# A change to a kernel

A Trainium2 kernel in raw Bass. Each change is traced through the code before it is run; then its result is given, and at the end why.

## The inputs

From the reference program:

~~~python
kernel_name = 'mk_adaln_ffn_d1_seqx_r2_1dd338'
~~~

The reference program's inputs, by name, type and shape:

~~~text
x: float32 [4, 1024, 512]
cond_512: float32 [4, 256]
L0_cond_W: float32 [1536, 512]
L0_cond_b: float32 [512]
L0_ffn_w1: float32 [2048, 512]
L0_ffn_b1: float32 [2048]
L0_ffn_w2: float32 [512, 2048]
L0_ffn_b2: float32 [512]
~~~

## The kernel

This version passes the check below. Parts that the changes do not touch are left out, as marked.

~~~python
from contextlib import ExitStack
import concourse.bass as bass
from concourse import mybir
ALU = mybir.AluOpType
ACT = mybir.ActivationFunctionType
AX = mybir.AxisListType
F32 = mybir.dt.float32
F32R = mybir.dt.float32r
BF16 = mybir.dt.bfloat16
I32 = mybir.dt.int32
I16 = mybir.dt.int16
I8 = mybir.dt.int8
U8 = mybir.dt.uint8
P = 128
TB = 512
EPS = 1e-8
LOWEST = -3.0e38
INT_EDGE = 2.0 ** 31
BANKS = 8
def adaln_quantized_ffn(nc, x, cond, cond_w, cond_b, w1, b1, w2, b2, out):
    B, S, D = x.shape
    C = cond.shape[1]
    F = w1.shape[0]
    T = B * S
    NB = T // TB
    KD = D // P
    FT = F // P
    TJ = TB // P
    KC = 2 * KD
    CK = C // P
    SLOTS = NB // 2
    FQ = FT // 4
    WC = 4 * D
    HB = FT * TB
    assert S == 2 * TB and D == TB and F == WC and NB == 2 * B == 2 * KD and NB % 4 == 0
    x_blocks = x.rearrange("b s d -> (b s) d").rearrange("(n p j) d -> n p (j d)", p=P, j=TJ)
    out_blocks = out.rearrange("b s d -> (b s) d").rearrange("(n p j) d -> n p (j d)", p=P, j=TJ)
# ... lines 38 to 40 left out
    spill = nc.dram_tensor("hidden_spill", [SLOTS, P, HB], F32, kind="Internal").ap()
    with ExitStack() as ctx:
        def sb(name, shape, dt=F32, stack=ctx):
            return stack.enter_context(nc.sbuf_tensor(name, shape, dt))
        def sem(name):
            return ctx.enter_context(nc.semaphore(name))
        ident = sb("ident", [P, P])
        ident_bf = sb("ident_bf", [P, P], BF16)
        ones_row = sb("ones_row", [1, P])
# ... lines 50 to 54 left out
        raw_max = sb("raw_max", [P, NB * KD])
        bias1 = sb("bias1", [P, KD, B])
        bias1_inv = sb("bias1_inv", [P, KD, B])
        top1 = sb("top1", [P, B, KD])
        col = sb("col", [P, 1])
        peak = sb("peak", [1, 2])
        s_in = sb("s_in", [P, 1])
        s_in_inv = sb("s_in_inv", [P, 1])
        wmax = sb("wmax", [P, 2, 4])
# ... lines 64 to 72 left out
        htop = sb("htop", [P, FT])
        s_h = sb("s_h", [P, 1])
        s_h_inv = sb("s_h_inv", [P, 1])
        s_quant = sb("s_quant", [P, FT])
        s2_b = sb("s2_b", [P, D])
        b2_b = sb("b2_b", [P, D])
        steps = sb("steps", [P, 2, 4, TB], I16)
        w1_t = sb("w1_t", [P, KD, F], BF16)
        w2_t = sb("w2_t", [P, FT, D], BF16)
        pool_r = sb("pool_r", [P, NB * 1024])
        pool_q = sb("pool_q", [P, 2 * WC])
        with ExitStack() as first:
            x_in = sb("x_in", [P, 2, TJ, D], F32, first)
            x_hi = sb("x_hi", [P, 2, KD, TB], F32R, first)
            x_lo = sb("x_lo", [P, 2, KD, TB], F32R, first)
            cw_hi = sb("cw_hi", [P, KD, D], F32R, first)
            cw_lo = sb("cw_lo", [P, KD, D], F32R, first)
        hidden = sb("hidden", [P, SLOTS * HB])
        raw = hidden[:, 2 * HB:4 * HB]
        cw_in = pool_r[:, 0:KD * D].rearrange("p (k o) -> p k o", k=KD)
# ... lines 93 to 99 left out
        act_q = pool_r[:, :].bitcast(BF16)
        x_res = pool_r
        w_in = pool_q[:, :].rearrange("p (b c) -> p b c", b=2)
        hid_q = [w1_t[:, :, :].rearrange("p k f -> p (k f)").rearrange("p (f t) -> p f t", t=TB),
                 pool_q[:, :].bitcast(BF16).rearrange("p (f t) -> p f t", t=TB)]
        b2_tmp = steps[:, 1, 0:2, :].bitcast(F32).rearrange("p a b -> p (a b)")
        steps_u8 = steps[:, :, :, :].bitcast(U8).rearrange("p a b t -> p (a b t)")
        bank = [ctx.enter_context(nc.psum_tensor(f"bank{i}", [P, 512], F32)) for i in range(BANKS)]
        XT = bank[0:4]
        REL = bank[4:6]
        WT = [bank[6][:, :].bitcast(BF16), bank[7][:, :].bitcast(BF16)]
        x_landed = [sem("x_landed0"), sem("x_landed1")]
        cw_landed = [sem(f"cw_landed{k}") for k in range(KD)]
        rest_landed = sem("rest_landed")
        rows_landed = sem("rows_landed")
# ... lines 115 to 118 left out
        dve_step = sem("dve_step")
        cols_turned = sem("cols_turned")
        cols_ready = sem("cols_ready")
        cw_hi_ready = sem("cw_hi_ready")
        cw_lo_ready = sem("cw_lo_ready")
        x_turned = sem("x_turned")
        hi_ready = sem("hi_ready")
        lo_ready = sem("lo_ready")
        rel_done = sem("rel_done")
        rel_taken = sem("rel_taken")
# ... lines 129 to 136 left out
        top_ready = sem("top_ready")
        top_turned = sem("top_turned")
        peak_ready = sem("peak_ready")
        peak_spread = sem("peak_spread")
        s_in_ready = sem("s_in_ready")
        act_steps_ready = sem("act_steps_ready")
        act_q_ready = sem("act_q_ready")
        sw2_spread = sem("sw2_spread")
        sw2_copied = sem("sw2_copied")
        h_done = sem("h_done")
        h_taken = sem("h_taken")
        spilled = [sem("spilled0"), sem("spilled1")]
        reloaded = [sem("reloaded0"), sem("reloaded1")]
        xres_landed = [sem("xres_landed0"), sem("xres_landed1")]
        s_quant_ready = sem("s_quant_ready")
        steps_ready = sem("steps_ready")
        hid_ready = sem("hid_ready")
        y_done = sem("y_done")
        y_taken = sem("y_taken")
        sums_ready = sem("sums_ready")
        stored = [sem("stored0"), sem("stored1")]
        block = ctx.enter_context(nc.Block())
        @block.sync
        def _(sp):
            def load_x(n, par):
                sp.dma_start(x_in[:, par, :, :].rearrange("p j d -> p (j d)"),
                             x_blocks[bass.ds(n, 1), :, :].rearrange("a p c -> (a p) c")
                             ).then_inc(x_landed[par], 16)
            def load_w(chunks, n, par):
                dst = w_in[:, par, :]
                src = chunks[bass.ds(n, 1)]
                if chunks is w1_chunks:
                    dst = dst.rearrange("p (j d) -> p j d", j=4)
                    src = src.rearrange("a p j d -> (a p) j d")
                else:
                    src = src.rearrange("a p f -> (a p) f")
                sp.dma_start(dst, src).then_inc(w_landed[par], 16)
            for par in range(2):
                sp.sem_inc(spilled[par], 16)
                sp.sem_inc(reloaded[par], 16)
            load_x(0, 0)
            for k in range(KD):
                sp.dma_start(cw_in[:, k, :], cw_rows[:, k, :]).then_inc(cw_landed[k], 16)
            load_x(1, 1)
# ... lines 181 to 211 left out
            def reload(n, it, par):
                sp.wait_ge(reloaded[par], 16 + 16 * FQ * it)
                for q in range(FQ):
                    sp.wait_ge(hid_ready, 2 + FQ * n + q + 1)
                    sp.dma_start(
                        hidden[:, bass.ds(n * HB + q * 4 * TB, 4 * TB)],
                        spill[bass.ds(n, 1), :, q * 4 * TB:(q + 1) * 4 * TB].rearrange("a p c -> (a p) c")
                    ).then_inc(reloaded[par], 16)
            def store(n, slot, blk, par):
                sp.wait_ge(y_taken, 2 + n + 1)
                sp.dma_start(out_blocks[bass.ds(blk, 1), :, :].rearrange("a p c -> (a p) c"),
                             x_res[:, bass.ds(slot * WC, WC)]).then_inc(stored[par], 16)
# ... lines 224 to 234 left out
            for n in range(SLOTS - 1):
                store(n + SLOTS, n, n, n % 2)
            n = SLOTS - 1
            for j in range(TJ):
                sp.wait_ge(y_taken, 2 + NB - 1 + j + 1)
                sp.dma_start(out_blocks[n, :, j * D:(j + 1) * D],
                             x_res[:, n * WC + j * D:n * WC + (j + 1) * D]).then_inc(stored[1], 16)
            sp.wait_ge(stored[0], 16 * SLOTS)
            sp.wait_ge(stored[1], 16 * (SLOTS - 1 + TJ))
        @block.gpsimd
        def _(pool):
            pool.memset(ident[:, :], 0.0).then_inc(zeroed, 1)
            pool.memset(ident_bf[:, :], 0.0).then_inc(zeroed, 1)
            pool.wait_ge(zeroed, 2)
            for m in (ident, ident_bf):
                pool.affine_select(out=m[:, :], in_=m[:, :], compare_op=ALU.not_equal, fill=1.0, base=0,
                                   pattern=[[-1, P]], channel_multiplier=1).then_inc(ident_ready, 1)
            for k in range(KD):
                pool.wait_ge(cw_landed[k], 16)
                pool.tensor_copy(cw_hi[:, k, :], cw_in[:, k, :]).then_inc(cw_hi_ready, 1)
        @block.tensor
        def _(pe):
            pe.sem_inc(w_turned, 1)
            pe.wait_ge(ident_ready, 2)
            def turn_x(n, it, par, bank_used):
                pe.wait_ge(x_landed[par], 16 * (it + 1))
                for k in range(KD):
                    if bank_used:
                        pe.wait_ge(lo_ready, KD * (n - 1) + k + 1)
                    for j in range(TJ):
                        mm = pe.transpose(XT[k][:, j * P:(j + 1) * P], x_in[:, par, j, k * P:(k + 1) * P],
                                          ident[:, :])
                    mm.then_inc(x_turned, 1)
            def relation(n, par, ot):
                pe.wait_ge(rel_taken, KD * n + ot + 1)
                for k in range(KD):
                    if ot == 0:
                        pe.wait_ge(lo_ready, KD * n + k + 1)
                    for m, (w, v) in enumerate(((cw_hi, x_hi), (cw_hi, x_lo), (cw_lo, x_hi))):
                        mm = pe.matmul(REL[ot % 2][:, :], w[:, k, ot * P:(ot + 1) * P], v[:, par, k, :],
                                       start=(k == 0 and m == 0), stop=(k == KD - 1 and m == 2))
                mm.then_inc(rel_done, 1)
            def turn_w(n, half):
                if half == 0:
                    pe.wait_ge(w_bf_ready, 1 + n + 1)
                pe.wait_ge(w_taken, 1 + 2 * n + half)
                for t in range(8):
                    c = (8 * half + t) * P
                    mm = pe.transpose(WT[half][:, t * P:(t + 1) * P], w_bf[:, c:c + P], ident_bf[:, :])
                mm.then_inc(w_turned, 1)
            turn_x(0, 0, 0, False)
            pe.wait_ge(rows_landed, 48)
            turned = bank[7]
            for k in range(CK):
# ... lines 289 to 292 left out
            with pe.Fori(0, NB // 2 - 1) as it:
                for par in range(2):
                    n = 2 * it + par
                    turn_x(n + 1, it + par, 1 - par, True)
                    for ot in range(KD):
                        relation(n, par, ot)
                    for half in range(2):
                        turn_w(n, half)
            n = NB - 2
            turn_x(n + 1, NB // 2 - 1, 1, True)
            for ot in range(KD):
                relation(n, 0, ot)
            for half in range(2):
                turn_w(n, half)
# ... lines 307 to 313 left out
                                   start=(k == 0), stop=(k == KC - 1))
            mm.then_inc(bias_done, 1)
            n = NB - 1
            for ot in range(KD):
                relation(n, 1, ot)
            for half in range(2):
                turn_w(n, half)
            def spread_peak(count):
                pe.wait_ge(top_ready, count)
                pe.transpose(XT[0][0:1, 0:P], col[:, :], ident[:, :]).then_inc(top_turned, 1)
                pe.wait_ge(peak_ready, count)
                pe.matmul(XT[1][:, 0:1], ones_row[:, :], peak[:, 1:2], start=True, stop=True
                          ).then_inc(peak_spread, 1)
            pe.wait_ge(sw_ready, NB)
            pe.wait_ge(lo_ready, KD * NB)
            for k in range(KD):
                mm = pe.matmul(XT[2][:, k * P:(k + 1) * P], sw2[:, k:k + 1].to_broadcast([P, P]),
                               ident[:, :], start=True, stop=True)
            mm.then_inc(sw2_spread, 1)
            spread_peak(1)
            pe.wait_ge(w_taken, 2 + 2 * NB)
            pe.wait_ge(sw2_copied, 1)
            for rnd in range(2):
                with pe.Fori(0, SLOTS) as slot:
                    n = rnd * SLOTS + slot
                    pe.wait_ge(act_q_ready, 1 + n + 1)
                    for ft in range(FT):
                        pe.wait_ge(h_taken, FT * n + ft + 1)
                        for k in range(KD):
                            mm = pe.matmul(bank[ft % BANKS][:, :], w1_t[:, k, ft * P:(ft + 1) * P],
                                           act_q[:, bass.ds(n * (KD * TB) + k * TB, TB)],
                                           start=(k == 0), stop=(k == KD - 1))
                        mm.then_inc(h_done, 1)
            spread_peak(2)
            pe.sem_inc(y_done, 1)
            def product2(n, par, tiles):
                for ft in range(FT):
                    if ft % 4 == 0:
                        pe.wait_ge(hid_ready, 2 + FQ * n + ft // 4 + 1)
                    for j in tiles:
                        mm = pe.matmul(bank[TJ * par + j][:, :], hid_q[par][:, ft, j * P:(j + 1) * P],
                                       w2_t[:, ft, :], start=(ft == 0), stop=(ft == FT - 1))
                mm.then_inc(y_done, 1)
            with pe.Fori(0, NB // 2 - 1) as it:
                for par in range(2):
                    pe.wait_ge(y_taken, 2 * it + par + 1)
                    product2(2 * it + par, par, range(TJ))
            pe.wait_ge(y_taken, NB - 2 + 1)
            product2(NB - 2, 0, range(TJ))
            pe.wait_ge(y_taken, NB - 1 + 1)
            for j in range(TJ):
                product2(NB - 1, 1, [j])
        @block.scalar
        def _(act):
            def take_hi(n, par):
                for k in range(KD):
                    act.wait_ge(x_turned, KD * n + k + 1)
                    act.activation(x_hi[:, par, k, :], XT[k][:, :], ACT.Copy,
                                   accum_out=xsum[:, bass.ds(n * KD + k, 1)]).then_inc(hi_ready, 1)
            def quantize_w(n, par, w2_rows):
                act.wait_ge(winv_ready, n + 1)
                act.wait_ge(w_bf_ready, 1 + n)
                for j in range(4):
                    act.activation(w_steps[:, j * D:(j + 1) * D], w_in[:, par, j * D:(j + 1) * D], ACT.Copy,
                                   scale=winv[:, par, 0 if w2_rows else j:1 if w2_rows else j + 1]).then_inc(w_steps_ready, 1)
            def take_w1(n, half):
                act.wait_ge(w_turned, 1 + 2 * n + half + 1)
                for j in range(2):
                    ft = 4 * n + 2 * half + j
                    ins = act.activation(
                        w1_t[:, :, bass.ds(ft * P, P)],
                        WT[half][:, j * KD * P:(j + 1) * KD * P].rearrange("p (k f) -> p k f", k=KD), ACT.Copy)
                ins.then_inc(w_taken, 1)
            def take_w2(n, half):
                act.wait_ge(w_turned, 1 + 2 * n + half + 1)
                act.activation(w2_t[:, 8 * half:8 * half + 8, bass.ds((n - KD) * P, P)],
                               WT[half][:, :].rearrange("p (f d) -> p f d", f=8), ACT.Copy
                               ).then_inc(w_taken, 1)
            act.dma_start(cond_rows, cond.rearrange("b (k p) -> b k p", p=P)).then_inc(rows_landed, 16)
            act.dma_start(condb_rows, cond_b.rearrange("(k p) -> k p", p=P)).then_inc(rows_landed, 16)
            act.dma_start(b1_rows, b1.rearrange("(k p) -> k p", p=P)).then_inc(rows_landed, 16)
            act.sem_inc(w_taken, 2)
            act.sem_inc(act_q_ready, 1)
            act.sem_inc(act_steps_ready, SLOTS + 1)
            take_hi(0, 0)
            with act.Fori(0, KD // 2) as it:
                for par in range(2):
                    n = 2 * it + par
# ... lines 402 to 415 left out
            def quantize_act(n, b):
                act.wait_ge(act_q_ready, 1 + n)
                for k in range(KD):
                    ins = act.activation(act_steps[:, k * TB:(k + 1) * TB],
                                         raw[:, bass.ds((n * KD + k) * TB, TB)], ACT.Identity,
                                         scale=s_in_inv[:, 0:1], bias=bias1_inv[:, k, bass.ds(b, 1)])
                ins.then_inc(act_steps_ready, 1)
                act.wait_ge(act_steps_ready, SLOTS + 1 + n + 1)
                act.activation(act_q[:, bass.ds(n * (KD * TB), KD * TB)], act_steps, ACT.Copy
                               ).then_inc(act_q_ready, 1)
# ... lines 426 to 429 left out
            def quantize_hidden(n, slot, q):
                act.wait_ge(hid_ready, FQ * n + q + 1)
                for f in range(4):
                    ft = 4 * q + f
                    ins = act.activation(steps[:, q % 2, f, :], hidden[:, bass.ds(slot * HB + ft * TB, TB)],
                                         ACT.Copy, scale=s_quant[:, ft:ft + 1])
                ins.then_inc(steps_ready, 1)
# ... lines 437 to 452 left out
        def _(dve):
            done = [0]
            def step(ins):
                done[0] += 1
                ins.then_inc(dve_step, 1)
                dve.wait_ge(dve_step, done[0])
            def take_lo(n, par, chunks=range(KD)):
                for k in chunks:
                    dve.wait_ge(hi_ready, KD * n + k + 1)
                    dve.tensor_tensor(x_lo[:, par, k, :], XT[k][:, :], x_hi[:, par, k, :].bitcast(F32),
                                      ALU.subtract).then_inc(lo_ready, 1)
            def take_relation(n, ot):
                dve.wait_ge(rel_done, KD * n + ot + 1)
                dve.tensor_scalar(raw[:, bass.ds((n * KD + ot) * TB, TB)], REL[ot % 2][:, :], 1.0, None,
                                  ALU.mult, ALU.max, accum_out=raw_max[:, bass.ds(n * KD + ot, 1)]
                                  ).then_inc(rel_taken, 1)
            def scale_w(n, it, par, w2_rows):
                base = done[0] + 2 * n
                cols = 1 if w2_rows else 4
                dve.wait_ge(w_landed[par], 16 * (it + 1))
                dve.tensor_reduce(wmax[:, par, 0:cols], w_in[:, par, :].rearrange("p (j d) -> p j d", j=cols),
                                  AX.X, ALU.max, apply_absolute_value=True).then_inc(dve_step, 1)
                dve.wait_ge(dve_step, base + 1)
                dve.tensor_scalar(wmax[:, par, 0:cols], wmax[:, par, 0:cols], EPS, 1.0 / 127.0, ALU.max, ALU.mult
                                  ).then_inc(dve_step, 1)
                dve.wait_ge(dve_step, base + 2)
                dve.tensor_copy(sw2[:, bass.ds(n - KD, 1)] if w2_rows else sw1[:, bass.ds(4 * n, 4)],
                                wmax[:, par, 0:cols]).then_inc(sw_ready, 1)
                dve.reciprocal(winv[:, par, 0:cols], wmax[:, par, 0:cols]).then_inc(winv_ready, 1)
            def cast_w(n):
                dve.wait_ge(w_steps_ready, 4 * (n + 1))
                dve.wait_ge(w_turned, 1 + 2 * n)
                dve.tensor_copy(w_bf, w_steps).then_inc(w_bf_ready, 1)
            step(dve.memset(ones_row[:, :], 1.0))
            step(dve.memset(hmax[:, :], LOWEST))
            dve.sem_inc(rel_taken, 2)
            dve.sem_inc(w_bf_ready, 1)
            for k in range(KD):
                dve.wait_ge(cw_landed[k], 16)
                dve.wait_ge(cw_hi_ready, k + 1)
                dve.tensor_tensor(cw_lo[:, k, :], cw_in[:, k, :], cw_hi[:, k, :].bitcast(F32), ALU.subtract
                                  ).then_inc(cw_lo_ready, 1)
                take_lo(0, 0, [k])
            dve.wait_ge(cols_turned, 1)
            step(dve.tensor_copy(cond_t[:, :, :], bank[7][:, 0:CK * B].rearrange("p (k b) -> p k b", k=CK)))
            step(dve.tensor_copy(condb_col[:, :], bank[7][:, 64:64 + KD]))
            dve.tensor_copy(b1_col[:, :], bank[7][:, 128:128 + FT]).then_inc(cols_ready, 1)
            def phase1_block(n, it, par, w2_rows, last):
                if not last:
                    take_lo(n + 1, 1 - par)
                take_relation(n, 0)
                scale_w(n, it, par, w2_rows)
                take_relation(n, 1)
                take_relation(n, 2)
                cast_w(n)
                if last:
                    done[0] += 2 * NB
                    dve.wait_ge(bias_done, 1)
                    for k in range(KD):
                        ins = dve.tensor_scalar(bias1[:, k, :], XT[0][:, k * B:(k + 1) * B],
                                                condb_col[:, k:k + 1], None, ALU.add)
                    step(ins)
                take_relation(n, 3)
            with dve.Fori(0, KD // 2) as it:
                for par in range(2):
                    phase1_block(2 * it + par, it, par, False, False)
            for n in range(KD, NB - 1):
# ... lines 520 to 524 left out
            dve.tensor_scalar(mean_t[:, :, :], mean_t[:, :, :], 1.0 / S, None, ALU.mult
                              ).then_inc(mean_ready, 1)
            phase1_block(NB - 1, NB // 2 - 1, 1, True, True)
            by_batch = raw_max[:, :].rearrange("p (b h k) -> p h b k", h=2, k=KD)
            dve.wait_ge(rel_taken, 2 + NB * KD)
            step(dve.tensor_tensor(top1[:, :, :], by_batch[:, 0], by_batch[:, 1], ALU.max))
            step(dve.tensor_tensor(top1[:, :, :], top1[:, :, :], bias1[:, :, :].rearrange("p k b -> p b k"),
                                   ALU.add))
            def scale_of(tops, axis, count, scale, inverse):
                dve.tensor_reduce(col[:, :], tops, axis, ALU.max).then_inc(top_ready, 1)
                dve.wait_ge(top_turned, count)
                step(dve.tensor_reduce(peak[:, 0:1], XT[0][0:1, 0:P], AX.X, ALU.max))
                dve.tensor_scalar(peak[:, 1:2], peak[:, 0:1], EPS, 1.0 / 255.0, ALU.max, ALU.mult
                                  ).then_inc(peak_ready, 1)
                dve.wait_ge(peak_spread, count)
                step(dve.tensor_copy(scale[:, :], XT[1][:, 0:1]))
                step(dve.reciprocal(inverse[:, :], scale[:, :]))
            scale_of(top1[:, :, :], AX.XY, 1, s_in, s_in_inv)
            dve.tensor_scalar(bias1_inv[:, :, :], bias1[:, :, :], s_in_inv[:, 0:1], None, ALU.mult
                              ).then_inc(s_in_ready, 1)
            for k in range(KD):
                ins = dve.tensor_scalar(steps[:, 1, k, :], raw[:, k * TB:(k + 1) * TB], bias1[:, k, 0:1],
                                        s_in_inv[:, 0:1], ALU.add, ALU.mult)
            ins.then_inc(act_steps_ready, 1)
            dve.wait_ge(act_steps_ready, SLOTS + 1 + 1)
            dve.tensor_scalar(act_q[:, 0:KD * TB], steps[:, 1, :, :].rearrange("p k t -> p (k t)"), 0.0, 255.0,
                              ALU.max, ALU.min).then_inc(act_q_ready, 1)
            def rounded(value, as_int, kept):
                step(dve.tensor_copy(as_int, value))
                step(dve.tensor_scalar(kept, value, -INT_EDGE, INT_EDGE, ALU.max, ALU.min))
                step(dve.tensor_tensor(value, value, kept, ALU.subtract))
                step(dve.tensor_tensor(value, value, as_int, ALU.add))
# ... lines 557 to 561 left out
            def take_h(n, slot, spill_wait):
                if spill_wait is None:
                    dve.wait_ge(act_steps_ready, 1 + SLOTS * slot)
                else:
                    dve.wait_ge(*spill_wait)
                dve.wait_ge(h_taken, BANKS + FT * n)
                for ft in range(FT):
                    dve.wait_ge(h_done, FT * n + ft + 1)
                    dve.tensor_scalar(hidden[:, bass.ds(slot * HB + ft * TB, TB)], bank[ft % BANKS][:, :],
                                      qb1[:, ft:ft + 1], hmax[:, ft:ft + 1], ALU.add, ALU.max,
                                      accum_out=hmax[:, ft:ft + 1]).then_inc(h_taken, 1)
# ... lines 573 to 581 left out
                    take_h(SLOTS + slot, slot, (spilled[par], 16 + 16 * FQ * (it + 1)))
            dve.wait_ge(h_taken, BANKS + FT * NB)
            step(dve.tensor_tensor(htop[:, :], hmax[:, :], s1[:, :], ALU.mult))
            scale_of(htop[:, :], AX.X, 2, s_h, s_h_inv)
            dve.sem_inc(hid_ready, 2)
            dve.tensor_scalar(s_quant[:, :], s1[:, :], s_h_inv[:, 0:1], None, ALU.mult
                              ).then_inc(s_quant_ready, 1)
            dve.wait_ge(s_quant_ready, 1)
            def cast_hidden(n, q, par, first=False):
                dve.wait_ge(steps_ready, FQ * n + q + 1)
                if q == 0 and not first:
                    dve.wait_ge(y_done, n)
                dve.tensor_scalar(hid_q[par][:, 4 * q:4 * q + 4, :], steps[:, q % 2, :, :], 0.0, 255.0,
                                  ALU.max, ALU.min).then_inc(hid_ready, 1)
            def finish_last():
                n = NB - 1
                xs = [x_res[:, (SLOTS - 1) * WC + j * D:(SLOTS - 1) * WC + (j + 1) * D] for j in range(TJ)]
                dve.wait_ge(xres_landed[1], 16 * SLOTS)
                for j in range(TJ):
                    dve.tensor_tensor(xs[j], xs[j], b2_b[:, :], ALU.add).then_inc(sums_ready, 1)
                for j in range(TJ):
                    y = bank[TJ + j][:, :]
                    dve.wait_ge(y_done, n + 2 + j)
                    dve.tensor_tensor(y, y, s2_b[:, :], ALU.mult).then_inc(sums_ready, 1)
                    dve.wait_ge(sums_ready, 2 * TJ * n + TJ + j + 1)
                    dve.tensor_tensor(xs[j], xs[j], y, ALU.add).then_inc(y_taken, 1)
            def finish(n, par, slot, landed):
                xs = [x_res[:, bass.ds(slot * WC + j * D, D)] for j in range(TJ)]
                ys = [bank[TJ * par + j][:, :] for j in range(TJ)]
                dve.wait_ge(xres_landed[par], landed)
                for j in range(TJ):
                    dve.tensor_tensor(xs[j], xs[j], b2_b[:, :], ALU.add).then_inc(sums_ready, 1)
                dve.wait_ge(y_done, n + 2)
                for j in range(TJ):
                    dve.tensor_tensor(ys[j], ys[j], s2_b[:, :], ALU.mult).then_inc(sums_ready, 1)
                for j in range(TJ):
                    dve.wait_ge(sums_ready, 2 * TJ * n + TJ + j + 1)
                    ins = dve.tensor_tensor(xs[j], xs[j], ys[j], ALU.add)
                ins.then_inc(y_taken, 1)
            dve.sem_inc(y_taken, 1)
            for f in range(4):
                ins = dve.tensor_scalar(steps[:, 0, f, :], hidden[:, f * TB:(f + 1) * TB], s_quant[:, f:f + 1],
                                        None, ALU.mult)
            step(ins)
            cast_hidden(0, 0, 0, first=True)
            step(dve.tensor_scalar(s2_b[:, :], s2_b[:, :], s_h[:, 0:1], None, ALU.mult))
            step(dve.tensor_scalar(b2_b[:, :], b2_b[:, :], s_h_inv[:, 0:1], None, ALU.mult))
            cast_hidden(0, 1, 0, first=True)
            rounded(b2_b[:, :], bank[4][:, :].bitcast(I32), bank[5][:, :])
            cast_hidden(0, 2, 0, first=True)
            step(dve.tensor_tensor(b2_b[:, :], b2_b[:, :], s2_b[:, :], ALU.mult))
            dve.sem_inc(y_taken, 1)
            cast_hidden(0, 3, 0, first=True)
            with dve.Fori(0, SLOTS // 2) as it:
                for par in range(2):
                    n = 2 * it + par
# ... lines 638 to 647 left out
_INS = ['x', 'cond_512', 'L0_cond_W', 'L0_cond_b', 'L0_ffn_w1', 'L0_ffn_b1', 'L0_ffn_w2', 'L0_ffn_b2']
def kernel(**inputs):
# ... lines 650 to 655 left out
    for name in _INS:
        a = _np.ascontiguousarray(inputs[name])
        arrays[f"in_{name}_dram"] = a
        args.append(nc.dram_tensor(f"in_{name}_dram", a.shape, _mybir.dt.from_np(a.dtype), kind="ExternalInput").ap())
    shape = inputs['x'].shape
    args.append(nc.dram_tensor("out_dram", shape, _mybir.dt.float32, kind="ExternalOutput").ap())
# ... lines 662 to 665 left out
~~~

## The check

Each version is built for the chip and then run in the instruction-level simulator with its race detector on. The run must end, and the outputs must be finite and agree with the reference within bounds. A version can fail by a data race, a semaphore race, a deadlock, NaN or inf, wrong values, a read of memory that it has not written, or a refusal by the build. The simulator fills memory that was never written with NaN and refuses most reads of bytes that still belong to an earlier tile.

## Change 1, to the kernel above

~~~diff
--- before.py
+++ after.py
@@ -57,7 +57,7 @@
         bias1_inv = sb("bias1_inv", [P, KD, B])
         top1 = sb("top1", [P, B, KD])
         col = sb("col", [P, 1])
-        peak = sb("peak", [1, 2])
+        peak = sb("peak", [1, 1])
         s_in = sb("s_in", [P, 1])
         s_in_inv = sb("s_in_inv", [P, 1])
         wmax = sb("wmax", [P, 2, 4])
@@ -108,6 +108,7 @@
         XT = bank[0:4]
         REL = bank[4:6]
         WT = [bank[6][:, :].bitcast(BF16), bank[7][:, :].bitcast(BF16)]
+        x0_landed = sem("x0_landed")
         x_landed = [sem("x_landed0"), sem("x_landed1")]
         cw_landed = [sem(f"cw_landed{k}") for k in range(KD)]
         rest_landed = sem("rest_landed")
@@ -140,6 +141,7 @@
         peak_spread = sem("peak_spread")
         s_in_ready = sem("s_in_ready")
         act_steps_ready = sem("act_steps_ready")
+        first_act_ready = sem("first_act_ready")
         act_q_ready = sem("act_q_ready")
         sw2_spread = sem("sw2_spread")
         sw2_copied = sem("sw2_copied")
@@ -150,11 +152,14 @@
         xres_landed = [sem("xres_landed0"), sem("xres_landed1")]
         s_quant_ready = sem("s_quant_ready")
         steps_ready = sem("steps_ready")
+        first_hid_ready = sem("first_hid_ready")
         hid_ready = sem("hid_ready")
         y_done = sem("y_done")
         y_taken = sem("y_taken")
         sums_ready = sem("sums_ready")
         stored = [sem("stored0"), sem("stored1")]
+        last_pieces = [(j, bank[TJ + j], slice(0, D)) for j in range(TJ - 1)]
+        last_pieces += [(TJ - 1, bank[BANKS - 1], slice(0, D // 2)), (TJ - 1, bank[0], slice(D // 2, D))]
         block = ctx.enter_context(nc.Block())
         @block.sync
         def _(sp):
@@ -174,7 +179,10 @@
             for par in range(2):
                 sp.sem_inc(spilled[par], 16)
                 sp.sem_inc(reloaded[par], 16)
-            load_x(0, 0)
+            for h, landed in enumerate((x0_landed, x_landed[0])):
+                half = slice(h * TJ // 2, (h + 1) * TJ // 2)
+                sp.dma_start(x_in[:, 0, half, :].rearrange("p j d -> p (j d)"),
+                             x_blocks[0, :, half.start * D:half.stop * D]).then_inc(landed, 16)
             for k in range(KD):
                 sp.dma_start(cw_in[:, k, :], cw_rows[:, k, :]).then_inc(cw_landed[k], 16)
             load_x(1, 1)
@@ -235,12 +243,13 @@
             for n in range(SLOTS - 1):
                 store(n + SLOTS, n, n, n % 2)
             n = SLOTS - 1
-            for j in range(TJ):
-                sp.wait_ge(y_taken, 2 + NB - 1 + j + 1)
-                sp.dma_start(out_blocks[n, :, j * D:(j + 1) * D],
-                             x_res[:, n * WC + j * D:n * WC + (j + 1) * D]).then_inc(stored[1], 16)
+            for i, (j, _, cols) in enumerate(last_pieces):
+                sp.wait_ge(y_taken, 2 + NB - 1 + i + 1)
+                sp.dma_start(out_blocks[n, :, j * D + cols.start:j * D + cols.stop],
+                             x_res[:, n * WC + j * D + cols.start:n * WC + j * D + cols.stop]
+                             ).then_inc(stored[1], 16)
             sp.wait_ge(stored[0], 16 * SLOTS)
-            sp.wait_ge(stored[1], 16 * (SLOTS - 1 + TJ))
+            sp.wait_ge(stored[1], 16 * (SLOTS - 1 + len(last_pieces)))
         @block.gpsimd
         def _(pool):
             pool.memset(ident[:, :], 0.0).then_inc(zeroed, 1)
@@ -249,18 +258,14 @@
             for m in (ident, ident_bf):
                 pool.affine_select(out=m[:, :], in_=m[:, :], compare_op=ALU.not_equal, fill=1.0, base=0,
                                    pattern=[[-1, P]], channel_multiplier=1).then_inc(ident_ready, 1)
-            for k in range(KD):
-                pool.wait_ge(cw_landed[k], 16)
-                pool.tensor_copy(cw_hi[:, k, :], cw_in[:, k, :]).then_inc(cw_hi_ready, 1)
         @block.tensor
         def _(pe):
             pe.sem_inc(w_turned, 1)
             pe.wait_ge(ident_ready, 2)
-            def turn_x(n, it, par, bank_used):
+            def turn_x(n, it, par):
                 pe.wait_ge(x_landed[par], 16 * (it + 1))
                 for k in range(KD):
-                    if bank_used:
-                        pe.wait_ge(lo_ready, KD * (n - 1) + k + 1)
+                    pe.wait_ge(lo_ready, KD * (n - 1) + k + 1)
                     for j in range(TJ):
                         mm = pe.transpose(XT[k][:, j * P:(j + 1) * P], x_in[:, par, j, k * P:(k + 1) * P],
                                           ident[:, :])
@@ -270,6 +275,7 @@
                 for k in range(KD):
                     if ot == 0:
                         pe.wait_ge(lo_ready, KD * n + k + 1)
+                        pe.wait_ge(cw_lo_ready, k + 1)
                     for m, (w, v) in enumerate(((cw_hi, x_hi), (cw_hi, x_lo), (cw_lo, x_hi))):
                         mm = pe.matmul(REL[ot % 2][:, :], w[:, k, ot * P:(ot + 1) * P], v[:, par, k, :],
                                        start=(k == 0 and m == 0), stop=(k == KD - 1 and m == 2))
@@ -282,7 +288,14 @@
                     c = (8 * half + t) * P
                     mm = pe.transpose(WT[half][:, t * P:(t + 1) * P], w_bf[:, c:c + P], ident_bf[:, :])
                 mm.then_inc(w_turned, 1)
-            turn_x(0, 0, 0, False)
+            for h, landed in enumerate((x0_landed, x_landed[0])):
+                pe.wait_ge(landed, 16)
+                for k in range(KD):
+                    for j in range(h * TJ // 2, (h + 1) * TJ // 2):
+                        mm = pe.transpose(XT[k][:, j * P:(j + 1) * P], x_in[:, 0, j, k * P:(k + 1) * P],
+                                          ident[:, :])
+                    if h == 1:
+                        mm.then_inc(x_turned, 1)
             pe.wait_ge(rows_landed, 48)
             turned = bank[7]
             for k in range(CK):
@@ -293,14 +306,16 @@
             with pe.Fori(0, NB // 2 - 1) as it:
                 for par in range(2):
                     n = 2 * it + par
-                    turn_x(n + 1, it + par, 1 - par, True)
-                    for ot in range(KD):
+                    relation(n, par, 0)
+                    turn_x(n + 1, it + par, 1 - par)
+                    for ot in range(1, KD):
                         relation(n, par, ot)
                     for half in range(2):
                         turn_w(n, half)
             n = NB - 2
-            turn_x(n + 1, NB // 2 - 1, 1, True)
-            for ot in range(KD):
+            relation(n, 0, 0)
+            turn_x(n + 1, NB // 2 - 1, 1)
+            for ot in range(1, KD):
                 relation(n, 0, ot)
             for half in range(2):
                 turn_w(n, half)
@@ -314,59 +329,81 @@
                                    start=(k == 0), stop=(k == KC - 1))
             mm.then_inc(bias_done, 1)
             n = NB - 1
-            for ot in range(KD):
+            for ot in range(KD - 1):
                 relation(n, 1, ot)
             for half in range(2):
                 turn_w(n, half)
-            def spread_peak(count):
-                pe.wait_ge(top_ready, count)
-                pe.transpose(XT[0][0:1, 0:P], col[:, :], ident[:, :]).then_inc(top_turned, 1)
-                pe.wait_ge(peak_ready, count)
-                pe.matmul(XT[1][:, 0:1], ones_row[:, :], peak[:, 1:2], start=True, stop=True
-                          ).then_inc(peak_spread, 1)
             pe.wait_ge(sw_ready, NB)
             pe.wait_ge(lo_ready, KD * NB)
             for k in range(KD):
                 mm = pe.matmul(XT[2][:, k * P:(k + 1) * P], sw2[:, k:k + 1].to_broadcast([P, P]),
                                ident[:, :], start=True, stop=True)
             mm.then_inc(sw2_spread, 1)
+            relation(n, 1, KD - 1)
+            def spread_peak(count):
+                pe.wait_ge(top_ready, count)
+                pe.transpose(XT[0][0:1, 0:P], col[:, :], ident[:, :]).then_inc(top_turned, 1)
+                pe.wait_ge(peak_ready, count)
+                pe.matmul(XT[1][:, 0:1], ones_row[:, :], peak[:, :], start=True, stop=True
+                          ).then_inc(peak_spread, 1)
             spread_peak(1)
             pe.wait_ge(w_taken, 2 + 2 * NB)
             pe.wait_ge(sw2_copied, 1)
-            for rnd in range(2):
-                with pe.Fori(0, SLOTS) as slot:
-                    n = rnd * SLOTS + slot
+            def product1(n, ft):
+                pe.wait_ge(h_taken, FT * n + ft + 1)
+                for k in range(KD):
+                    mm = pe.matmul(bank[ft % BANKS][:, :], w1_t[:, k, ft * P:(ft + 1) * P],
+                                   act_q[:, bass.ds(n * (KD * TB) + k * TB, TB)],
+                                   start=(k == 0), stop=(k == KD - 1))
+                mm.then_inc(h_done, 1)
+            pe.wait_ge(h_taken, BANKS)
+            for k in range(KD):
+                pe.wait_ge(first_act_ready, k + 1)
+                for ft in range(BANKS):
+                    mm = pe.matmul(bank[ft][:, :], w1_t[:, k, ft * P:(ft + 1) * P], act_q[:, k * TB:(k + 1) * TB],
+                                   start=(k == 0), stop=(k == KD - 1))
+                    if k == KD - 1:
+                        mm.then_inc(h_done, 1)
+            for ft in range(BANKS, FT):
+                product1(0, ft)
+            for blocks in ((1, SLOTS), (SLOTS, NB)):
+                with pe.Fori(*blocks) as n:
                     pe.wait_ge(act_q_ready, 1 + n + 1)
                     for ft in range(FT):
-                        pe.wait_ge(h_taken, FT * n + ft + 1)
-                        for k in range(KD):
-                            mm = pe.matmul(bank[ft % BANKS][:, :], w1_t[:, k, ft * P:(ft + 1) * P],
-                                           act_q[:, bass.ds(n * (KD * TB) + k * TB, TB)],
-                                           start=(k == 0), stop=(k == KD - 1))
-                        mm.then_inc(h_done, 1)
+                        product1(n, ft)
             spread_peak(2)
             pe.sem_inc(y_done, 1)
-            def product2(n, par, tiles):
+            def product2(n, par, tiles, first=False):
                 for ft in range(FT):
-                    if ft % 4 == 0:
+                    if first and ft < 4:
+                        pe.wait_ge(first_hid_ready, ft + 1)
+                    elif ft % 4 == 0:
                         pe.wait_ge(hid_ready, 2 + FQ * n + ft // 4 + 1)
                     for j in tiles:
                         mm = pe.matmul(bank[TJ * par + j][:, :], hid_q[par][:, ft, j * P:(j + 1) * P],
                                        w2_t[:, ft, :], start=(ft == 0), stop=(ft == FT - 1))
                 mm.then_inc(y_done, 1)
-            with pe.Fori(0, NB // 2 - 1) as it:
+            for n in range(2):
+                pe.wait_ge(y_taken, n + 1)
+                product2(n, n, range(TJ), first=(n == 0))
+            with pe.Fori(1, NB // 2 - 1) as it:
                 for par in range(2):
                     pe.wait_ge(y_taken, 2 * it + par + 1)
                     product2(2 * it + par, par, range(TJ))
             pe.wait_ge(y_taken, NB - 2 + 1)
             product2(NB - 2, 0, range(TJ))
             pe.wait_ge(y_taken, NB - 1 + 1)
-            for j in range(TJ):
-                product2(NB - 1, 1, [j])
+            for i, (j, y_bank, cols) in enumerate(last_pieces):
+                if i == TJ:
+                    pe.wait_ge(y_taken, NB + 1)
+                for ft in range(FT):
+                    mm = pe.matmul(y_bank[:, cols], hid_q[1][:, ft, j * P:(j + 1) * P], w2_t[:, ft, cols],
+                                   start=(ft == 0), stop=(ft == FT - 1))
+                mm.then_inc(y_done, 1)
         @block.scalar
         def _(act):
-            def take_hi(n, par):
-                for k in range(KD):
+            def take_hi(n, par, chunks=range(KD)):
+                for k in chunks:
                     act.wait_ge(x_turned, KD * n + k + 1)
                     act.activation(x_hi[:, par, k, :], XT[k][:, :], ACT.Copy,
                                    accum_out=xsum[:, bass.ds(n * KD + k, 1)]).then_inc(hi_ready, 1)
@@ -393,9 +430,12 @@
             act.dma_start(condb_rows, cond_b.rearrange("(k p) -> k p", p=P)).then_inc(rows_landed, 16)
             act.dma_start(b1_rows, b1.rearrange("(k p) -> k p", p=P)).then_inc(rows_landed, 16)
             act.sem_inc(w_taken, 2)
-            act.sem_inc(act_q_ready, 1)
+            act.sem_inc(act_q_ready, 2)
             act.sem_inc(act_steps_ready, SLOTS + 1)
-            take_hi(0, 0)
+            for k in range(KD):
+                take_hi(0, 0, [k])
+                act.wait_ge(cw_landed[k], 16)
+                act.activation(cw_hi[:, k, :], cw_in[:, k, :], ACT.Copy).then_inc(cw_hi_ready, 1)
             with act.Fori(0, KD // 2) as it:
                 for par in range(2):
                     n = 2 * it + par
@@ -456,6 +496,10 @@
                 done[0] += 1
                 ins.then_inc(dve_step, 1)
                 dve.wait_ge(dve_step, done[0])
+            def mark(ins):
+                done[0] += 1
+                ins.then_inc(dve_step, 1)
+                return done[0]
             def take_lo(n, par, chunks=range(KD)):
                 for k in chunks:
                     dve.wait_ge(hi_ready, KD * n + k + 1)
@@ -485,23 +529,27 @@
                 dve.tensor_copy(w_bf, w_steps).then_inc(w_bf_ready, 1)
             step(dve.memset(ones_row[:, :], 1.0))
             step(dve.memset(hmax[:, :], LOWEST))
+            step(dve.memset(raw_max[:, :], LOWEST))
             dve.sem_inc(rel_taken, 2)
             dve.sem_inc(w_bf_ready, 1)
             for k in range(KD):
+                take_lo(0, 0, [k])
                 dve.wait_ge(cw_landed[k], 16)
                 dve.wait_ge(cw_hi_ready, k + 1)
                 dve.tensor_tensor(cw_lo[:, k, :], cw_in[:, k, :], cw_hi[:, k, :].bitcast(F32), ALU.subtract
                                   ).then_inc(cw_lo_ready, 1)
-                take_lo(0, 0, [k])
             dve.wait_ge(cols_turned, 1)
             step(dve.tensor_copy(cond_t[:, :, :], bank[7][:, 0:CK * B].rearrange("p (k b) -> p k b", k=CK)))
             step(dve.tensor_copy(condb_col[:, :], bank[7][:, 64:64 + KD]))
             dve.tensor_copy(b1_col[:, :], bank[7][:, 128:128 + FT]).then_inc(cols_ready, 1)
             def phase1_block(n, it, par, w2_rows, last):
-                if not last:
+                if last:
+                    scale_w(n, it, par, w2_rows)
+                    take_relation(n, 0)
+                else:
+                    take_relation(n, 0)
+                    scale_w(n, it, par, w2_rows)
                     take_lo(n + 1, 1 - par)
-                take_relation(n, 0)
-                scale_w(n, it, par, w2_rows)
                 take_relation(n, 1)
                 take_relation(n, 2)
                 cast_w(n)
@@ -512,7 +560,12 @@
                         ins = dve.tensor_scalar(bias1[:, k, :], XT[0][:, k * B:(k + 1) * B],
                                                 condb_col[:, k:k + 1], None, ALU.add)
                     step(ins)
+                    step(dve.tensor_tensor(top1[:, :, :], by_batch[:, 0], by_batch[:, 1], ALU.max))
+                    step(dve.tensor_tensor(top1[:, :, :], top1[:, :, :],
+                                           bias1[:, :, :].rearrange("p k b -> p b k"), ALU.add))
+                    step(dve.tensor_reduce(col[:, :], top1[:, :, :], AX.XY, ALU.max))
                 take_relation(n, 3)
+            by_batch = raw_max[:, :].rearrange("p (b h k) -> p h b k", h=2, k=KD)
             with dve.Fori(0, KD // 2) as it:
                 for par in range(2):
                     phase1_block(2 * it + par, it, par, False, False)
@@ -525,30 +578,36 @@
             dve.tensor_scalar(mean_t[:, :, :], mean_t[:, :, :], 1.0 / S, None, ALU.mult
                               ).then_inc(mean_ready, 1)
             phase1_block(NB - 1, NB // 2 - 1, 1, True, True)
-            by_batch = raw_max[:, :].rearrange("p (b h k) -> p h b k", h=2, k=KD)
-            dve.wait_ge(rel_taken, 2 + NB * KD)
-            step(dve.tensor_tensor(top1[:, :, :], by_batch[:, 0], by_batch[:, 1], ALU.max))
-            step(dve.tensor_tensor(top1[:, :, :], top1[:, :, :], bias1[:, :, :].rearrange("p k b -> p b k"),
-                                   ALU.add))
-            def scale_of(tops, axis, count, scale, inverse):
-                dve.tensor_reduce(col[:, :], tops, axis, ALU.max).then_inc(top_ready, 1)
+            def scale_of(count, scale, inverse):
                 dve.wait_ge(top_turned, count)
-                step(dve.tensor_reduce(peak[:, 0:1], XT[0][0:1, 0:P], AX.X, ALU.max))
-                dve.tensor_scalar(peak[:, 1:2], peak[:, 0:1], EPS, 1.0 / 255.0, ALU.max, ALU.mult
+                row = XT[0][0:1, 0:P]
+                dve.tensor_scalar(row, row, 1.0 / 255.0, EPS / 255.0, ALU.mult, ALU.max, accum_out=peak[:, :]
                                   ).then_inc(peak_ready, 1)
                 dve.wait_ge(peak_spread, count)
-                step(dve.tensor_copy(scale[:, :], XT[1][:, 0:1]))
-                step(dve.reciprocal(inverse[:, :], scale[:, :]))
-            scale_of(top1[:, :, :], AX.XY, 1, s_in, s_in_inv)
-            dve.tensor_scalar(bias1_inv[:, :, :], bias1[:, :, :], s_in_inv[:, 0:1], None, ALU.mult
-                              ).then_inc(s_in_ready, 1)
-            for k in range(KD):
-                ins = dve.tensor_scalar(steps[:, 1, k, :], raw[:, k * TB:(k + 1) * TB], bias1[:, k, 0:1],
-                                        s_in_inv[:, 0:1], ALU.add, ALU.mult)
-            ins.then_inc(act_steps_ready, 1)
-            dve.wait_ge(act_steps_ready, SLOTS + 1 + 1)
-            dve.tensor_scalar(act_q[:, 0:KD * TB], steps[:, 1, :, :].rearrange("p k t -> p (k t)"), 0.0, 255.0,
-                              ALU.max, ALU.min).then_inc(act_q_ready, 1)
+                inverted = mark(dve.reciprocal(inverse[:, :], XT[1][:, 0:1]))
+                copied = mark(dve.tensor_copy(scale[:, :], XT[1][:, 0:1]))
+                return inverted, copied
+            n = NB - 1
+            dve.wait_ge(rel_taken, 2 + NB * KD)
+            dve.tensor_scalar(col[:, :], raw_max[:, NB * KD - 1:NB * KD], bias1[:, KD - 1, B - 1:B], col[:, 0:1],
+                              ALU.add, ALU.max).then_inc(top_ready, 1)
+            inverted, copied = scale_of(1, s_in, s_in_inv)
+            dve.wait_ge(dve_step, inverted)
+            quantized = []
+            for k in range(KD + 1):
+                if k < KD:
+                    quantized.append(mark(dve.tensor_scalar(
+                        steps[:, 1, k, :], raw[:, k * TB:(k + 1) * TB], bias1[:, k, 0:1], s_in_inv[:, 0:1],
+                        ALU.add, ALU.mult)))
+                if k == 0:
+                    dve.tensor_scalar(bias1_inv[:, :, :], bias1[:, :, :], s_in_inv[:, 0:1], None, ALU.mult
+                                      ).then_inc(s_in_ready, 1)
+                if k > 0:
+                    dve.wait_ge(dve_step, quantized[k - 1])
+                    dve.tensor_scalar(act_q[:, (k - 1) * TB:k * TB], steps[:, 1, k - 1, :], 0.0, 255.0,
+                                      ALU.max, ALU.min).then_inc(first_act_ready, 1)
+            dve.sem_inc(act_steps_ready, 1)
+            dve.wait_ge(dve_step, copied)
             def rounded(value, as_int, kept):
                 step(dve.tensor_copy(as_int, value))
                 step(dve.tensor_scalar(kept, value, -INT_EDGE, INT_EDGE, ALU.max, ALU.min))
@@ -582,29 +641,32 @@
                     take_h(SLOTS + slot, slot, (spilled[par], 16 + 16 * FQ * (it + 1)))
             dve.wait_ge(h_taken, BANKS + FT * NB)
             step(dve.tensor_tensor(htop[:, :], hmax[:, :], s1[:, :], ALU.mult))
-            scale_of(htop[:, :], AX.X, 2, s_h, s_h_inv)
+            dve.tensor_reduce(col[:, :], htop[:, :], AX.X, ALU.max).then_inc(top_ready, 1)
+            inverted, copied = scale_of(2, s_h, s_h_inv)
             dve.sem_inc(hid_ready, 2)
+            dve.wait_ge(dve_step, inverted)
             dve.tensor_scalar(s_quant[:, :], s1[:, :], s_h_inv[:, 0:1], None, ALU.mult
                               ).then_inc(s_quant_ready, 1)
             dve.wait_ge(s_quant_ready, 1)
-            def cast_hidden(n, q, par, first=False):
+            def cast_hidden(n, q, par):
                 dve.wait_ge(steps_ready, FQ * n + q + 1)
-                if q == 0 and not first:
+                if q == 0:
                     dve.wait_ge(y_done, n)
                 dve.tensor_scalar(hid_q[par][:, 4 * q:4 * q + 4, :], steps[:, q % 2, :, :], 0.0, 255.0,
                                   ALU.max, ALU.min).then_inc(hid_ready, 1)
             def finish_last():
                 n = NB - 1
-                xs = [x_res[:, (SLOTS - 1) * WC + j * D:(SLOTS - 1) * WC + (j + 1) * D] for j in range(TJ)]
+                base = (SLOTS - 1) * WC
                 dve.wait_ge(xres_landed[1], 16 * SLOTS)
                 for j in range(TJ):
-                    dve.tensor_tensor(xs[j], xs[j], b2_b[:, :], ALU.add).then_inc(sums_ready, 1)
-                for j in range(TJ):
-                    y = bank[TJ + j][:, :]
-                    dve.wait_ge(y_done, n + 2 + j)
-                    dve.tensor_tensor(y, y, s2_b[:, :], ALU.mult).then_inc(sums_ready, 1)
-                    dve.wait_ge(sums_ready, 2 * TJ * n + TJ + j + 1)
-                    dve.tensor_tensor(xs[j], xs[j], y, ALU.add).then_inc(y_taken, 1)
+                    xs = x_res[:, base + j * D:base + (j + 1) * D]
+                    dve.tensor_tensor(xs, xs, b2_b[:, :], ALU.add).then_inc(sums_ready, 1)
+                for i, (j, y_bank, cols) in enumerate(last_pieces):
+                    y, xs = y_bank[:, cols], x_res[:, base + j * D + cols.start:base + j * D + cols.stop]
+                    dve.wait_ge(y_done, n + 2 + i)
+                    dve.tensor_tensor(y, y, s2_b[:, cols], ALU.mult).then_inc(sums_ready, 1)
+                    dve.wait_ge(sums_ready, 2 * TJ * n + TJ + i + 1)
+                    dve.tensor_tensor(xs, xs, y, ALU.add).then_inc(y_taken, 1)
             def finish(n, par, slot, landed):
                 xs = [x_res[:, bass.ds(slot * WC + j * D, D)] for j in range(TJ)]
                 ys = [bank[TJ * par + j][:, :] for j in range(TJ)]
@@ -619,19 +681,26 @@
                     ins = dve.tensor_tensor(xs[j], xs[j], ys[j], ALU.add)
                 ins.then_inc(y_taken, 1)
             dve.sem_inc(y_taken, 1)
-            for f in range(4):
-                ins = dve.tensor_scalar(steps[:, 0, f, :], hidden[:, f * TB:(f + 1) * TB], s_quant[:, f:f + 1],
-                                        None, ALU.mult)
-            step(ins)
-            cast_hidden(0, 0, 0, first=True)
+            quantized = []
+            for f in range(4 + 1):
+                if f < 4:
+                    quantized.append(mark(dve.tensor_scalar(
+                        steps[:, 0, f, :], hidden[:, f * TB:(f + 1) * TB], s_quant[:, f:f + 1], None, ALU.mult)))
+                if f > 0:
+                    dve.wait_ge(dve_step, quantized[f - 1])
+                    dve.tensor_scalar(hid_q[0][:, f - 1, :], steps[:, 0, f - 1, :], 0.0, 255.0,
+                                      ALU.max, ALU.min).then_inc(first_hid_ready, 1)
+            dve.wait_ge(first_hid_ready, 4)
+            dve.sem_inc(hid_ready, 1)
+            dve.wait_ge(dve_step, copied)
             step(dve.tensor_scalar(s2_b[:, :], s2_b[:, :], s_h[:, 0:1], None, ALU.mult))
             step(dve.tensor_scalar(b2_b[:, :], b2_b[:, :], s_h_inv[:, 0:1], None, ALU.mult))
-            cast_hidden(0, 1, 0, first=True)
+            cast_hidden(0, 1, 0)
             rounded(b2_b[:, :], bank[4][:, :].bitcast(I32), bank[5][:, :])
-            cast_hidden(0, 2, 0, first=True)
+            cast_hidden(0, 2, 0)
             step(dve.tensor_tensor(b2_b[:, :], b2_b[:, :], s2_b[:, :], ALU.mult))
             dve.sem_inc(y_taken, 1)
-            cast_hidden(0, 3, 0, first=True)
+            cast_hidden(0, 3, 0)
             with dve.Fori(0, SLOTS // 2) as it:
                 for par in range(2):
                     n = 2 * it + par
~~~

### Trace

1. The diff in order.
 - `peak` shrinks to [1,1].
 - New semaphores: `x0_landed`, `first_act_ready`, `first_hid_ready`.
 - `last_pieces` has five entries: banks 4, 5, 6, then bank 7 columns 0:256, then bank 0 columns 256:512.
 - SP splits the first x load and stores five last pieces.
 - GpSimd loses the `cw_hi` copies; ACT gains them.
 - PE: a halved first turn, relation 0 ahead of `turn_x`, the `sw2` spread ahead of the last relation, a k-major first product1, `first_hid_ready` for block 0, and an open-coded last product.
 - DVE: `mark`, a memset of `raw_max`, reordered phase 1, an early `top1`, a fused `scale_of`, piecewise quantization, a new `finish_last`.

2. First x block. The halves increment `x0_landed` and `x_landed[0]` by 16 each, and PE waits for 16 on each. Only h == 1 increments `x_turned`, after all four j of bank k, so `take_hi` sees a full bank. The later wait `16 * (it + 1)` still counts one increment per block. Closed.

3. Who writes `cw_hi` before PE reads it? ACT does, after `cw_landed[k]`. DVE waits `cw_hi_ready, k + 1` and then increments `cw_lo_ready`; PE now waits `cw_lo_ready, k + 1`. That covers both factors.

4. Can the new phase 1 order deadlock or overwrite? For n=0, relation 0 needs `lo_ready` 1..4 and `rel_taken` 1 (initial 2). DVE takes it, scales w, then waits for `hi_ready` of block 1, which needs `turn_x(1)`; PE issues that right after relation 0. For n=2, `x_hi[1]` is rewritten after `x_turned` of block 3, which PE issues behind relation(1). The Trainium skill's TensorE page says MATMULs start and complete in program order, so the old reads are over. In the last block `scale_w` comes first, so `sw_ready` reaches NB without relation 3; `cast_w` precedes it too. No cycle in the printed lines; the ACT loop body is left out.

5. Is `top1` read over an unwritten `raw_max` column? The memset fills it with LOWEST, and only column NB*KD-1 is missing. It is merged later through `bias1[:, KD - 1, B - 1:B]` and `col`, behind `rel_taken, 2 + NB * KD`. Index NB*KD-1 is b=B-1, h=1, k=KD-1, matching. Earlier columns precede the `step` on bias1, whose semaphore comes from a later instruction of the strict-FIFO Vector queue.

6. `scale_of`: the row lies in PSUM as fp32, one tensor input, and 1/255 multiplied with floor EPS/255 equals the former clamp and scale. `take_h` already uses the accumulator form with two scalars and max. `peak[:, :]` is [1,1], so the ones_row product is [P,1]. The copy of XT[1] is followed in the queue by `s_quant`, and DVE waits `s_quant_ready, 1` before `y_taken` rises, so bank 1 is not overwritten early. Closed.

7. First act block. `quantized[k-1]` is awaited before each clamp; each clamp increments `first_act_ready`; PE waits k+1. `act_q_ready` starts at 2, ACT's block 1 makes 3, and PE waits `1 + n + 1` = 3. `act_steps_ready` for n=1 needs SLOTS+3 = SLOTS+1 plus one from DVE and one from ACT. The eight accumulation groups sit in eight different banks, so `start` in one does not clear another. `h_done` rises in ft order at k = KD-1. The initial `h_taken` increment is in left-out lines; `take_h` assumes BANKS, which agrees.

8. First hidden block. `first_hid_ready` rises 1..4; PE waits ft+1. DVE then adds 1 to `hid_ready`, making 3, the value the old cast gave. ACT's q=2, which rewrites `steps[:, 0]`, waits 3, after all four clamps completed. Closed.

9. Last product, counts. `y_done` starts at 1; product2(NB-2) makes NB; piece i makes NB+1+i, and `finish_last` waits `n + 2 + i` = NB+1+i. Bank 0 was read by finish(NB-2), which makes `y_taken` 2+NB-1 = NB+1; PE waits that at i == TJ. Banks 4..7 were used by block NB-3, whose finish makes NB; PE waits NB. Stores wait NB+2+i. These agree.

10. Last product, operands. Who orders `hid_q[1][:, ft, ...]` for block NB-1 before the read? Formerly `product2(NB - 1, 1, [j])` carried `pe.wait_ge(hid_ready, 2 + FQ * n + ft // 4 + 1)`. The replacement loop holds only `pe.wait_ge(y_taken, NB + 1)` at i == 4 and matmuls. The wait left the code together with the call. What PE has seen by then: product2(NB-2) waited `hid_ready` up to 2 + 4*(NB-2) + 4 = 4*NB - 2, with FQ = 4, covering block NB-2. The last block's casts raise it to 4*NB - 1 through 4*NB + 2, and nobody on PE awaits those.

11. Does `y_taken >= NB` stand in for it? That value comes from finish(NB-3). The DVE loop body is partly left out, but the prologue casts only block 0 and the `Fori` starts at n=0 immediately after. Finishing block n at trip n therefore goes with casting block n+1, so cast(NB-1) falls at trip NB-2, after finish(NB-3). Also `cast_hidden(NB-1, 0)` waits `y_done, NB-1`, product2(NB-3), so the casts may still be running while PE is in product2(NB-2). The `y_taken, NB + 1` wait is too late: pieces 0 to 3 have read by then.

12. Consequence. DVE's write of `hid_q[1]` (block NB-1) and PE's read at pieces 0..3 have no semaphore between them. Engines synchronize only through semaphores, as the Trainium skill's architecture page says. The bytes hold finite values of block NB-3 if PE is early, so neither NaN nor an unwritten read would come first. In timing the casts may well finish in time, making values right; the detector would still see an unordered pair.

13. Weighing. The other new accesses close: the riskiest, bank 0 for the fifth piece, by `pe.wait_ge(y_taken, NB + 1)`. The missing `hid_ready` wait is present on every schedule as an unordered write and read in SBUF. Wrong values would be only a possible later symptom. The forecast is a data race on `hid_q[1]` in the last block, with residual doubt from the left-out DVE lines.

Verdict before the run: it fails with a data race (chance of passing: 9 in 100).

### Result

The version failed with a data race.

~~~text
RaceCondition: Single-core race (core 0)
READ(pool_q) without proper synchronization with prior op WRITE(pool_q) which is DVE instruction #394, but this READ is only synchronized with DVE instructions through #393.
Prior Instruction I-3892 : DVE TensorScalarPtr wait:S[y_done]>=7 out=[dt.bfloat16@pool_q_set:[[8192, 128], [1, 2048]]] in=[dt.int16@steps_set:[[4096, 128], [1, 2048]], 0, 255] op0=AluOpType.max reverse0=False op1=AluOpType.min reverse1=False apply_transpose=False is_tensor_scalar_addr=False is_scalar_tensor_tensor=False is_tensor_tensor_scan=False negate_second_output=False  update:S[hid_ready]++1
Current Instruction I-1752 :  PE Matmult wait:S[y_taken]>=8 out=[dt.float32@bank4_set:[[512, 128], [1, 512]]] in=[dt.bfloat16@w2_t_set:[[8192, 128], [1, 512]], dt.bfloat16@pool_q_set:[[8192, 128], [1, 128]]] start_tensor_calc=True stop_tensor_calc=False tile_size=(128, 128) tile_position=(0, 0) 
~~~

## Trying a fix

Step 10 found it. With NB 8, DVE #394 is cast_hidden(7, 0), waiting `y_done` 7 and writing `pool_q`; PE I-1752 is piece 0 (bank4), gated only by `y_taken` 8. The repair restores the dropped `hid_ready` wait before each group of four `ft`.

~~~diff
--- before.py
+++ after.py
@@ -398,4 +398,6 @@
                     pe.wait_ge(y_taken, NB + 1)
                 for ft in range(FT):
+                    if ft % 4 == 0:
+                        pe.wait_ge(hid_ready, 2 + FQ * (NB - 1) + ft // 4 + 1)
                     mm = pe.matmul(y_bank[:, cols], hid_q[1][:, ft, j * P:(j + 1) * P], w2_t[:, ft, cols],
                                    start=(ft == 0), stop=(ft == FT - 1))
~~~

The waits run from 4*NB - 1 to 4*NB + 2, the values that the last four casts give, so each cast is complete before its reads; the later pieces find them met. The casts need `y_done` NB - 1, long reached, so no cycle arises. The five pieces agree in `y_done`, `sums_ready`, `y_taken` and `stored`. What remains is a hidden fault in the fifth piece or in the values, which the stop at piece 0 left unchecked. Chance of passing: 90 in 100.

The patched version passed the check.

The pass confirms that the missing `hid_ready` waits were the fault. It also clears, in the simulator, the fifth piece and the output values, which the stop at piece 0 had left unchecked; the patched version was not run on a chip. The patch cures the fault and keeps the whole change. Waits repeated in pieces 1 to 4 are already met and add no order. The try's claim that no cycle arises also rests on left-out lines of the DVE and ACT loops, which issue the last casts and raise the `steps_ready` that they wait for; the pass agrees with it.

## Why change 1 failed

The Trainium skill's architecture page states the rule: engines run in parallel and synchronize only through semaphores. Before the change, `product2` itself carried a `hid_ready` wait for each group of four `ft`, so each cast of the last block was complete before its read. A chip without that wait could read an older block's bytes; whether its timing would do so was not run.

The trace in hindsight. The deciding step is 10, and its arithmetic holds: the last `hid_ready` wait before the open-coded loop is for 4*NB - 2, and the last block's casts come after that count.

Step 11 rested on left-out lines of the DVE loop when it placed the last cast after `finish(NB-3)`. The message supports that placement, since PE was synchronized with DVE up to the instruction before the cast. Step 7 left the initial `h_taken` increment to unseen lines, and the patched version's pass agrees with the assumed value. Step 12's "may well finish in time" is a guess about timing that the result does not settle.

To carry over. When a helper call is replaced by an open-coded loop, list every wait inside the helper and check that each access in the loop is still ordered, by that wait or by another, after the accesses that the wait covered.
